# Query and key band loads spread over three places, gate-logit transposes moved one projection later, and unused helpers removed

A Trainium2 kernel in raw Bass, reviewed for correctness before it was run.

## The reference

~~~python
import numpy as np
import jax
import jax.numpy as jnp
def _softmax(x, axis=-1):
    return jax.nn.softmax(x, axis=axis)
def _gelu(x):
    return jax.nn.gelu(x, approximate=True)
def _silu(x):
    return jax.nn.silu(x)
def _sigmoid(x):
    return jax.nn.sigmoid(x)
def _layernorm(x, axis=-1, eps=1e-05):
    m = jnp.mean(x, axis=axis, keepdims=True)
    v = jnp.var(x, axis=axis, keepdims=True)
    return (x - m) / jnp.sqrt(v + eps)
def _scatter_add(tgt, idx, src, axis=0):
    return tgt.at[idx].add(src)
def _segment_sum(src, seg, n):
    return jax.ops.segment_sum(src, seg, n)
kernel_name = 'mk_conv_seq_d1_conv_nchw256_r2_a9ddb2'
def setup_inputs(seed: int=0):
    np.random.seed(seed)
    _w = jnp.asarray
    def _rec_inputs():
        import jax
        import jax.numpy as jnp
        _gk = jax.random.key(seed)
        x = -0.0009896 + 1 * jax.random.normal(jax.random.fold_in(_gk, 1), (2, 128, 56, 56), jnp.float32)
        return x
    x = _rec_inputs()
    def _L0_conv_setup():
        import jax, jax.numpy as jnp
        import numpy as np
        from jax import lax
        DIM, HEADS, BS, TOPK, WIN = (128, 8, 8, 4, 7)
        HID = 2 * DIM
        B, H, W = (2, 56, 56)
        def _lin(x, w, b=None):
            y = jnp.einsum('...c,oc->...o', x, w)
            return y if b is None else y + b
        def _ln(x, w, b, eps=1e-06):
            mu = jnp.mean(x, -1, keepdims=True)
            var = jnp.mean((x - mu) ** 2, -1, keepdims=True)
            return (x - mu) * lax.rsqrt(var + eps) * w + b
        def _mha(Q, K, V, wq_w, wq_b, wk_w, wk_b, wv_w, wv_b, p_w, p_b):
            Bq, Nq, C = Q.shape
            h, d = (HEADS, C // HEADS)
            scale = d ** (-0.5)
            q = _lin(Q, wq_w, wq_b).reshape(Bq, Nq, h, d)
            k = _lin(K, wk_w, wk_b).reshape(Bq, -1, h, d)
            v = _lin(V, wv_w, wv_b).reshape(Bq, -1, h, d)
            attn = jax.nn.softmax(jnp.einsum('bnhd,bmhd->bhnm', q, k) * scale, axis=-1)
            out = jnp.einsum('bhnm,bmhd->bnhd', attn, v).reshape(Bq, Nq, C)
            return _lin(out, p_w, p_b)
        def _forward(x, pos_w, pos_b, n1_w, n1_b, n2_w, n2_b, wq_w, wq_b, wk_w, wk_b, wv_w, wv_b, pj_w, pj_b, s1_w, s1_b, s2_w, s2_b, g_w, g_b, pin_w, dw_w, pout_w):
            Bx, C, Hx, Wx = x.shape
            pos = lax.conv_general_dilated(x, pos_w, (1, 1), 'SAME', dimension_numbers=('NCHW', 'OIHW', 'NCHW'), feature_group_count=C)
            x = x + pos + pos_b[None, :, None, None] * 0 + pos_b[None, :, None, None]
            feat = jnp.transpose(x, (0, 2, 3, 1))
            Nq = Hx * Wx
            Q = feat.reshape(Bx, Nq, C)
            nH, nW = (Hx // BS, Wx // BS)
            nB = nH * nW
            blk = feat.reshape(Bx, nH, BS, nW, BS, C).transpose(0, 1, 3, 2, 4, 5)
            blk = blk.reshape(Bx, nB, BS * BS, C).mean(axis=2)
            hsc = jax.nn.gelu(_lin(blk, s1_w, s1_b), approximate=False)
            scores = _lin(hsc, s2_w, s2_b)[..., 0]
            topk = min(TOPK, nB)
            _, idx = lax.top_k(scores, topk)
            K_sel = jnp.take_along_axis(blk, idx[:, :, None], axis=1)
            y_cmp = _mha(Q, blk, blk, wq_w[0], wq_b[0], wk_w[0], wk_b[0], wv_w[0], wv_b[0], pj_w[0], pj_b[0])
            y_sel = _mha(Q, K_sel, K_sel, wq_w[1], wq_b[1], wk_w[1], wk_b[1], wv_w[1], wv_b[1], pj_w[1], pj_b[1])
            pad = WIN // 2
            padded = jnp.pad(feat, ((0, 0), (pad, pad), (pad, pad), (0, 0)), mode='edge')
            patches = jnp.stack([padded[:, dy:dy + Hx, dx:dx + Wx, :] for dy in range(WIN) for dx in range(WIN)], axis=3)
            patches = patches.reshape(Bx, Nq, WIN * WIN, C)
            h, d = (HEADS, C // HEADS)
            scale = d ** (-0.5)
            q = _lin(Q, wq_w[2], wq_b[2]).reshape(Bx, Nq, h, d)
            k = _lin(patches, wk_w[2], wk_b[2]).reshape(Bx, Nq, WIN * WIN, h, d)
            v = _lin(patches, wv_w[2], wv_b[2]).reshape(Bx, Nq, WIN * WIN, h, d)
            attn = jax.nn.softmax(jnp.einsum('bnhd,bnwhd->bnhw', q, k) * scale, axis=-1)
            y_win = jnp.einsum('bnhw,bnwhd->bnhd', attn, v).reshape(Bx, Nq, C)
            y_win = _lin(y_win, pj_w[2], pj_b[2])
            qn = _ln(Q, n1_w, n1_b)
            g = jax.nn.softmax(_lin(qn, g_w, g_b), axis=-1)
            y = g[..., 0:1] * y_cmp + g[..., 1:2] * y_sel + g[..., 2:3] * y_win + Q
            ym = y.reshape(Bx, Hx, Wx, C)
            t = _lin(ym, pin_w)
            t = lax.conv_general_dilated(t, dw_w, (1, 1), 'SAME', dimension_numbers=('NHWC', 'HWIO', 'NHWC'), feature_group_count=2 * HID)
            x1, x2 = jnp.split(t, 2, axis=-1)
            mlp = _lin(jax.nn.gelu(x1, approximate=False) * x2, pout_w)
            ym = _ln(ym + mlp, n2_w, n2_b)
            return jnp.transpose(ym, (0, 3, 1, 2))
        key = jax.random.key(seed)
        ks = jax.random.split(key, 16)
        s = 0.02
        C = DIM
        inp = {'x': jax.random.normal(ks[0], (B, C, H, W), jnp.float32), 'pos_w': jax.random.normal(ks[1], (C, 1, 3, 3), jnp.float32) * s, 'pos_b': jnp.zeros((C,), jnp.float32), 'n1_w': jnp.ones((C,), jnp.float32), 'n1_b': jnp.zeros((C,), jnp.float32), 'n2_w': jnp.ones((C,), jnp.float32), 'n2_b': jnp.zeros((C,), jnp.float32), 'wq_w': jax.random.normal(ks[2], (3, C, C), jnp.float32) * s, 'wq_b': jnp.zeros((3, C), jnp.float32), 'wk_w': jax.random.normal(ks[3], (3, C, C), jnp.float32) * s, 'wk_b': jnp.zeros((3, C), jnp.float32), 'wv_w': jax.random.normal(ks[4], (3, C, C), jnp.float32) * s, 'wv_b': jnp.zeros((3, C), jnp.float32), 'pj_w': jax.random.normal(ks[5], (3, C, C), jnp.float32) * s, 'pj_b': jnp.zeros((3, C), jnp.float32), 's1_w': jax.random.normal(ks[6], (C // 2, C), jnp.float32) * s, 's1_b': jnp.zeros((C // 2,), jnp.float32), 's2_w': jax.random.normal(ks[7], (1, C // 2), jnp.float32) * s, 's2_b': jnp.zeros((1,), jnp.float32), 'g_w': jax.random.normal(ks[8], (3, C), jnp.float32) * s, 'g_b': jnp.zeros((3,), jnp.float32), 'pin_w': jax.random.normal(ks[9], (2 * HID, C), jnp.float32) * s, 'dw_w': jax.random.normal(ks[10], (3, 3, 1, 2 * HID), jnp.float32) * s, 'pout_w': jax.random.normal(ks[11], (C, HID), jnp.float32) * s}
        return inp
    _L0_conv_all = _L0_conv_setup()
    _L0_conv_in = {k: v for k, v in _L0_conv_all.items() if k in ('pos_w', 'pos_b', 'n1_w', 'n1_b', 'n2_w', 'n2_b', 'wq_w', 'wq_b', 'wk_w', 'wk_b', 'wv_w', 'wv_b', 'pj_w', 'pj_b', 's1_w', 's1_b', 's2_w', 's2_b', 'g_w', 'g_b', 'pin_w', 'dw_w', 'pout_w')}
    del _L0_conv_all
    return {'x': x, 'L0_conv_pos_w': _L0_conv_in['pos_w'], 'L0_conv_pos_b': _L0_conv_in['pos_b'], 'L0_conv_n1_w': _L0_conv_in['n1_w'], 'L0_conv_n1_b': _L0_conv_in['n1_b'], 'L0_conv_n2_w': _L0_conv_in['n2_w'], 'L0_conv_n2_b': _L0_conv_in['n2_b'], 'L0_conv_wq_w': _L0_conv_in['wq_w'], 'L0_conv_wq_b': _L0_conv_in['wq_b'], 'L0_conv_wk_w': _L0_conv_in['wk_w'], 'L0_conv_wk_b': _L0_conv_in['wk_b'], 'L0_conv_wv_w': _L0_conv_in['wv_w'], 'L0_conv_wv_b': _L0_conv_in['wv_b'], 'L0_conv_pj_w': _L0_conv_in['pj_w'], 'L0_conv_pj_b': _L0_conv_in['pj_b'], 'L0_conv_s1_w': _L0_conv_in['s1_w'], 'L0_conv_s1_b': _L0_conv_in['s1_b'], 'L0_conv_s2_w': _L0_conv_in['s2_w'], 'L0_conv_s2_b': _L0_conv_in['s2_b'], 'L0_conv_g_w': _L0_conv_in['g_w'], 'L0_conv_g_b': _L0_conv_in['g_b'], 'L0_conv_pin_w': _L0_conv_in['pin_w'], 'L0_conv_dw_w': _L0_conv_in['dw_w'], 'L0_conv_pout_w': _L0_conv_in['pout_w']}
def reference(x, L0_conv_pos_w, L0_conv_pos_b, L0_conv_n1_w, L0_conv_n1_b, L0_conv_n2_w, L0_conv_n2_b, L0_conv_wq_w, L0_conv_wq_b, L0_conv_wk_w, L0_conv_wk_b, L0_conv_wv_w, L0_conv_wv_b, L0_conv_pj_w, L0_conv_pj_b, L0_conv_s1_w, L0_conv_s1_b, L0_conv_s2_w, L0_conv_s2_b, L0_conv_g_w, L0_conv_g_b, L0_conv_pin_w, L0_conv_dw_w, L0_conv_pout_w):
    import jax
    import jax.numpy as jnp
    def _L0_conv_ref(x, pos_w, pos_b, n1_w, n1_b, n2_w, n2_b, wq_w, wq_b, wk_w, wk_b, wv_w, wv_b, pj_w, pj_b, s1_w, s1_b, s2_w, s2_b, g_w, g_b, pin_w, dw_w, pout_w):
        import jax, jax.numpy as jnp
        import numpy as np
        from jax import lax
        DIM, HEADS, BS, TOPK, WIN = (128, 8, 8, 4, 7)
        HID = 2 * DIM
        B, H, W = (2, 56, 56)
        def _lin(x, w, b=None):
            y = jnp.einsum('...c,oc->...o', x, w)
            return y if b is None else y + b
        def _ln(x, w, b, eps=1e-06):
            mu = jnp.mean(x, -1, keepdims=True)
            var = jnp.mean((x - mu) ** 2, -1, keepdims=True)
            return (x - mu) * lax.rsqrt(var + eps) * w + b
        def _mha(Q, K, V, wq_w, wq_b, wk_w, wk_b, wv_w, wv_b, p_w, p_b):
            Bq, Nq, C = Q.shape
            h, d = (HEADS, C // HEADS)
            scale = d ** (-0.5)
            q = _lin(Q, wq_w, wq_b).reshape(Bq, Nq, h, d)
            k = _lin(K, wk_w, wk_b).reshape(Bq, -1, h, d)
            v = _lin(V, wv_w, wv_b).reshape(Bq, -1, h, d)
            attn = jax.nn.softmax(jnp.einsum('bnhd,bmhd->bhnm', q, k) * scale, axis=-1)
            out = jnp.einsum('bhnm,bmhd->bnhd', attn, v).reshape(Bq, Nq, C)
            return _lin(out, p_w, p_b)
        def _forward(x, pos_w, pos_b, n1_w, n1_b, n2_w, n2_b, wq_w, wq_b, wk_w, wk_b, wv_w, wv_b, pj_w, pj_b, s1_w, s1_b, s2_w, s2_b, g_w, g_b, pin_w, dw_w, pout_w):
            Bx, C, Hx, Wx = x.shape
            pos = lax.conv_general_dilated(x, pos_w, (1, 1), 'SAME', dimension_numbers=('NCHW', 'OIHW', 'NCHW'), feature_group_count=C)
            x = x + pos + pos_b[None, :, None, None] * 0 + pos_b[None, :, None, None]
            feat = jnp.transpose(x, (0, 2, 3, 1))
            Nq = Hx * Wx
            Q = feat.reshape(Bx, Nq, C)
            nH, nW = (Hx // BS, Wx // BS)
            nB = nH * nW
            blk = feat.reshape(Bx, nH, BS, nW, BS, C).transpose(0, 1, 3, 2, 4, 5)
            blk = blk.reshape(Bx, nB, BS * BS, C).mean(axis=2)
            hsc = jax.nn.gelu(_lin(blk, s1_w, s1_b), approximate=False)
            scores = _lin(hsc, s2_w, s2_b)[..., 0]
            topk = min(TOPK, nB)
            _, idx = lax.top_k(scores, topk)
            K_sel = jnp.take_along_axis(blk, idx[:, :, None], axis=1)
            y_cmp = _mha(Q, blk, blk, wq_w[0], wq_b[0], wk_w[0], wk_b[0], wv_w[0], wv_b[0], pj_w[0], pj_b[0])
            y_sel = _mha(Q, K_sel, K_sel, wq_w[1], wq_b[1], wk_w[1], wk_b[1], wv_w[1], wv_b[1], pj_w[1], pj_b[1])
            pad = WIN // 2
            padded = jnp.pad(feat, ((0, 0), (pad, pad), (pad, pad), (0, 0)), mode='edge')
            patches = jnp.stack([padded[:, dy:dy + Hx, dx:dx + Wx, :] for dy in range(WIN) for dx in range(WIN)], axis=3)
            patches = patches.reshape(Bx, Nq, WIN * WIN, C)
            h, d = (HEADS, C // HEADS)
            scale = d ** (-0.5)
            q = _lin(Q, wq_w[2], wq_b[2]).reshape(Bx, Nq, h, d)
            k = _lin(patches, wk_w[2], wk_b[2]).reshape(Bx, Nq, WIN * WIN, h, d)
            v = _lin(patches, wv_w[2], wv_b[2]).reshape(Bx, Nq, WIN * WIN, h, d)
            attn = jax.nn.softmax(jnp.einsum('bnhd,bnwhd->bnhw', q, k) * scale, axis=-1)
            y_win = jnp.einsum('bnhw,bnwhd->bnhd', attn, v).reshape(Bx, Nq, C)
            y_win = _lin(y_win, pj_w[2], pj_b[2])
            qn = _ln(Q, n1_w, n1_b)
            g = jax.nn.softmax(_lin(qn, g_w, g_b), axis=-1)
            y = g[..., 0:1] * y_cmp + g[..., 1:2] * y_sel + g[..., 2:3] * y_win + Q
            ym = y.reshape(Bx, Hx, Wx, C)
            t = _lin(ym, pin_w)
            t = lax.conv_general_dilated(t, dw_w, (1, 1), 'SAME', dimension_numbers=('NHWC', 'HWIO', 'NHWC'), feature_group_count=2 * HID)
            x1, x2 = jnp.split(t, 2, axis=-1)
            mlp = _lin(jax.nn.gelu(x1, approximate=False) * x2, pout_w)
            ym = _ln(ym + mlp, n2_w, n2_b)
            return jnp.transpose(ym, (0, 3, 1, 2))
        return _forward(x, pos_w, pos_b, n1_w, n1_b, n2_w, n2_b, wq_w, wq_b, wk_w, wk_b, wv_w, wv_b, pj_w, pj_b, s1_w, s1_b, s2_w, s2_b, g_w, g_b, pin_w, dw_w, pout_w)
    def _gn(v, G=32, eps=1e-05):
        B_, C_, H_, W_ = v.shape
        g = v.reshape(B_, G, C_ // G, H_, W_)
        m = jnp.mean(g, axis=(2, 3, 4), keepdims=True)
        s = jnp.var(g, axis=(2, 3, 4), keepdims=True)
        return ((g - m) / jnp.sqrt(s + eps)).reshape(v.shape)
    def _ln_c(v, eps=1e-06):
        m = jnp.mean(v, axis=1, keepdims=True)
        s = jnp.var(v, axis=1, keepdims=True)
        return (v - m) / jnp.sqrt(s + eps)
    def _ln_t(v, eps=1e-05):
        m = jnp.mean(v, axis=-1, keepdims=True)
        s = jnp.var(v, axis=-1, keepdims=True)
        return (v - m) / jnp.sqrt(s + eps)
    def _to_tokens(v):
        B_, C_, H_, W_ = v.shape
        return v.reshape(B_, C_, H_ * W_).transpose(0, 2, 1)
    def _from_tokens(t, like):
        B_, C_, H_, W_ = like.shape
        return t.transpose(0, 2, 1).reshape(B_, C_, H_, W_)
    x = _L0_conv_ref(x, L0_conv_pos_w, L0_conv_pos_b, L0_conv_n1_w, L0_conv_n1_b, L0_conv_n2_w, L0_conv_n2_b, L0_conv_wq_w, L0_conv_wq_b, L0_conv_wk_w, L0_conv_wk_b, L0_conv_wv_w, L0_conv_wv_b, L0_conv_pj_w, L0_conv_pj_b, L0_conv_s1_w, L0_conv_s1_b, L0_conv_s2_w, L0_conv_s2_b, L0_conv_g_w, L0_conv_g_b, L0_conv_pin_w, L0_conv_dw_w, L0_conv_pout_w)
    return x
_drawn_inputs = setup_inputs
def setup_inputs(seed=0):
    import zlib
    import numpy as np
    out = dict(_drawn_inputs(seed))
    spreads = {'L0_conv_pos_b': (0.0, 0.1),
     'L0_conv_n1_w': (1.0, 0.6),
     'L0_conv_n1_b': (0.0, 0.8),
     'L0_conv_n2_w': (1.0, 0.2),
     'L0_conv_n2_b': (0.0, 0.1),
     'L0_conv_wq_b': (0.0, 0.8),
     'L0_conv_wk_b': (0.0, 0.8),
     'L0_conv_wv_b': (0.0, 0.602),
     'L0_conv_pj_b': (0.0, 0.1),
     'L0_conv_s1_b': (0.0, 0.8),
     'L0_conv_g_b': (0.0, 0.8)}
    factors = {'L0_conv_wq_w': 8.0,
     'L0_conv_wk_w': 8.0,
     'L0_conv_wv_w': 8.0,
     'L0_conv_pj_w': 4.095,
     'L0_conv_s1_w': 8.0,
     'L0_conv_s2_w': 8.0,
     'L0_conv_g_w': 5.748,
     'L0_conv_pin_w': 8.0,
     'L0_conv_dw_w': 8.0,
     'L0_conv_pout_w': 8.0}
    for name, (base, spread) in spreads.items():
        noise = np.random.default_rng([zlib.crc32(name.encode()), seed]).standard_normal(out[name].shape)
        drawn = base * np.exp(spread * noise) if base else spread * noise
        out[name] = jnp.asarray(drawn.astype(out[name].dtype))
    for name, factor in factors.items():
        out[name] = (out[name] * factor).astype(out[name].dtype)
    return out
~~~

## The kernel before

This version passed the check below.

Parts that the change does not touch are left out, as marked.

~~~python
from contextlib import ExitStack
import numpy as np
import concourse.bass as bass
from concourse import mybir
F32 = mybir.dt.float32
BF16 = mybir.dt.bfloat16
U32 = mybir.dt.uint32
ALU = mybir.AluOpType
ACT = mybir.ActivationFunctionType
AX = mybir.AxisListType
ds = bass.ds
C = 128
IMAGES = 2
SIDE = 56
PIX = SIDE * SIDE
HEADS, DH = 8, 16
BLOCK = 8
NBS = SIDE // BLOCK
NBLK = NBS * NBS
TOPK = 4
WIN = 7
PAD = WIN // 2
PSIDE = SIDE + 2 * PAD
PPIX = PSIDE * PSIDE
BANDS = SIDE // BLOCK
BAND = BLOCK * SIDE
SUBC = 7
SUB = BLOCK * SUBC
SUBS = SIDE // SUBC
TILE = 2 * SUB
TILES = SUBS // 2
KROWS = BLOCK + WIN - 1
KCOLS = SUBC + WIN - 1
HCOLS = (7, KCOLS - 7)
HKEYS = [n * KROWS for n in HCOLS]
KEYS = max(HKEYS)
KBAND = KROWS * PSIDE
TCOLS = 2 * SUBC + WIN - 1
PAIRS = HEADS // 2
VH = DH + 1
VROW = HEADS * VH
QUAD = 32
KC = 2 * NBLK + 2 * TOPK
SC = PAIRS * KC
SLOT = (1, 0, 2)
TERMS = ((0, 1), (0, 0), (1, 1), (1, 0), (2, 0), (0, 2))
MASK0 = len(TERMS) * DH
SHIFT0 = 126
HID = 2 * C
RING = 4
URING = 9
SCALE = float(DH) ** -0.5
EPS = 1e-6
BIG = 2.0 ** 99
WNAMES = ("wq0", "wq1", "wq2", "wk0", "wk1", "wk2", "wv0", "wv1", "wv2", "pj0", "pj1")
WCOL = {n: C * k for k, n in enumerate(WNAMES)}
# ... lines 57 to 60 left out
NW = WCOL["pj2"] + 2 * C
V_POSW, V_POSB, V_N1W, V_N1B, V_N2W, V_N2B, V_BQ, V_BK, V_DW, V_S1B, V_S2, V_GW = 0, 9, 10, 11, 12, 13, 14, 17, 20, 56, 57, 58
NV = 61
R_BV, R_GB, R_S2B, NR = 0, 3 * C, 3 * C + 3, 3 * C + 4
CI, CH, CVM, CIO, CM, CD, CG, CE = 0, 128, 136, 204, 205, 208, 336, 464
NC32 = CE + SC
TAPS = [(dy, dx) for dy in (-1, 0, 1) for dx in (-1, 0, 1)]
SIDE_TAPS = [t for t in range(9) if t != 4]
# ... lines 69 to 103 left out
def build(nc, x, wts, vecs, rows, pjb, dwr, c32, cmask, out):
    ctx = ExitStack()
    with ctx:
        def sb(name, shape, dt=F32, stack=ctx):
            return stack.enter_context(nc.sbuf_tensor(name, shape, dt))
        sems = {}
        def sem(name):
            if name not in sems:
                sems[name] = ctx.enter_context(nc.semaphore(name))
            return sems[name]
        q_dram = nc.dram_tensor("q_parts", [3, C, IMAGES, PIX], BF16, kind="Internal").ap()
        k_dram = nc.dram_tensor("k_parts", [3, C, IMAGES, BANDS * KBAND], BF16, kind="Internal").ap()
        v_dram = nc.dram_tensor("v_rows", [IMAGES, PSIDE, PSIDE, VROW], F32, kind="Internal").ap()
        v_flat = v_dram.rearrange("i r c v -> i (r c) v")
        PS = ctx.enter_context(nc.psum_tensor("banks", [128, 8, 512], F32))
        W = sb("W", [128, NW])
# ... lines 120 to 127 left out
        X = sb("X", [128, IMAGES, PIX])
        G = sb("G", [TILE, IMAGES, BANDS, 12, 4])
        c1 = sb("c1", [128, 8])
        att = ctx.enter_context(ExitStack())
        FP = sb("FP", [128, IMAGES, PSIDE, PSIDE], F32, att)
        XT = sb("XT", [128, IMAGES, PIX], F32, att)
        GB = FP[:].rearrange("p i r c -> p (i r c)")[:, 0:IMAGES * PIX].rearrange("p (i n) -> p i n", i=IMAGES)
        early = ctx.enter_context(ExitStack())
        XH = sb("XH", [128, IMAGES, PIX], BF16, early)
        XL = sb("XL", [128, IMAGES, PIX], BF16, early)
# ... lines 138 to 141 left out
        ES = [sb(f"ES{m}", [35, SC], BF16, early) for m in range(IMAGES)]
        VB = [sb(f"VB{m}", [KC, PAIRS, 68], F32, early) for m in range(IMAGES)]
# ... lines 144 to 146 left out
        with ExitStack() as s1:
# ... lines 148 to 155 left out
            R = sb("R", [128, IMAGES, KC], F32, s1)
            k0 = sb("k0", [128, NBLK], F32, s1)
            k1 = sb("k1", [128, TOPK], F32, s1)
            KM = sb("KM", [128, PAIRS, KC], F32, s1)
# ... lines 160 to 175 left out
            NG = IMAGES * BANDS * 12
            gst = sb("gst", [TILE, NG], F32, s1)
            gmx = sb("gmx", [TILE, NG], F32, s1)
        with ExitStack() as s2:
# ... lines 180 to 182 left out
            MV = [sb(f"MV{n}", [35, TILE], BF16, s2) for n in range(2)]
            PC = [sb(f"PC{n}", [KC, PAIRS * TILE], F32, s2) for n in range(2)]
# ... lines 185 to 189 left out
        with ExitStack() as s3:
            K = [sb(f"K{m}", [128, HEADS * KBAND + 64], BF16, s3) for m in range(IMAGES)]
            Q = [sb(f"Q{m}", [128, HEADS, BAND], BF16, s3) for m in range(IMAGES)]
            Vw = [sb(f"Vw{n}", [KEYS, 2, VROW], F32, s3) for n in range(4)]
            P = [sb(f"P{n}", [KEYS, HEADS * SUB], F32, s3) for n in range(4)]
# ... lines 195 to 197 left out
            OB = [sb(f"OB{n}", [128, 2, BAND], F32, s3) for n in range(2)]
            SR = [sb(f"SR{n}", [HEADS * SUBS, SUB], F32, s3) for n in range(2)]
            RB = [sb(f"RB{n}", [4, 2, BAND], F32, s3) for n in range(2)]
            ON = [sb(f"ON{n}", [128, 2, BAND], F32, s3) for n in range(2)]
# ... lines 202 to 204 left out
        with ExitStack() as s4:
            T = [sb(f"T{n}", [128, PIX], F32, s4) for n in range(2)]
            AC = [sb(f"AC{n}", [128, PIX], F32, s4) for n in range(3)]
            U = [sb(f"U{n}", [128, URING, BAND], F32, s4) for n in range(2)]
            YP = sb("YP", [128, IMAGES, SIDE + 2, SIDE + 2], F32, s4)
            WT = sb("WT", [128, 9, HID], F32, s4)
            zc = [sb(f"zc{n}", [128, BAND], F32, s4) for n in range(2)]
            zq = [sb(f"zq{n}", [128, BAND], F32, s4) for n in range(2)]
            sd = [sb(f"sd{n}", [128, BAND], F32, s4) for n in range(2)]
            zo = [sb(f"zo{n}", [128, BAND], F32, s4) for n in range(2)]
        def w(name, n=C, off=0):
            return W[:, WCOL[name] + off:WCOL[name] + off + n]
        def v(col, n=1, p=128):
            return vec[0:p, col:col + n]
        LOADS = 6
        block = ctx.enter_context(nc.Block())
        pjobs = [(m, "k", h * KBAND // 2, KBAND // 2) for m in range(IMAGES) for h in range(2 * BANDS)]
        pjobs += [(m, "q", b * BAND, BAND) for m in range(IMAGES) for b in range(BANDS)]
        NPJ = len(pjobs)
        vjobs = [(m, g, min(4, 31 - 4 * g)) for m in range(IMAGES) for g in range(8)]
        NVJ = len(vjobs)
        gjobs = [(m, b) for m in range(IMAGES) for b in range(BANDS)]
        NGJ = len(gjobs)
        assert NPJ == 3 * NGJ
        VPLACES = sorted([3 * k + 1 for k in range(NGJ)] + [2, 5])
        assert len(VPLACES) == NVJ
        PEB = 5
        PBANKS = (5, 6, 3)
        CT = IMAGES * BANDS * TILES
        CB = IMAGES * TILES
        CLAG = 5
        def each_tile(i, last, emit):
            for k in range(CLAG if last else CB):
                emit(i, k)
        def at(i, k, lag, per, total):
            turn, place = divmod(k - lag, per)
            if isinstance(i, int):
                n = per * i + k - lag
                if n < 0 or n >= total:
                    return None
            return per * i + (k - lag), i + turn, place
        def run_loop(eng, body, turns, tail):
            body(0, False)
            with eng.Fori(1, turns) as i:
                body(i, False)
            if tail:
                body(turns, True)
        STEPJ = 2 * SUBS
        WB = IMAGES * STEPJ
        WTOT = WB * BANDS
        NTAIL = 8
        LEAD = 8
        def pa_jobs(k):
            jobs = [("A", k + LEAD)]
            if k % 4 == 1:
                jobs.append(("S", (k + 3) // 4))
            if k % 16 == 10:
                jobs.append(("D", (k - 26) // 16))
            if k % 16 == 15:
                jobs.append(("Y", (k - 31) // 16))
            return jobs
        PER = {"A": WB, "S": WB // 4, "D": WB // 16, "Y": WB // 16}
        TOT = {"A": WTOT, "S": WTOT // 4, "D": WTOT // 16, "Y": WTOT // 16}
        def pa_real(kind, i, n):
            a = PER[kind] * i + n
            return 0 <= a < TOT[kind]
        PAPER = sum(len(pa_jobs(k)) for k in range(WB))
        assert PAPER % 2 == 0
        PRE = LEAD
        pa_table, used, local = {}, {0: 0, 1: 0}, -sum(len(pa_jobs(k)) for k in range(-PRE, 0))
        done = 0
        for q in range(-PRE, WB * (BANDS + 1)):
            for kind, n in pa_jobs(q):
                if pa_real(kind, 0, n):
# ... lines 279 to 282 left out
        def pa_list(i, ks):
            res = []
            for k in ks:
                for kind, n in pa_jobs(k):
                    if not isinstance(i, int):
                        slot, before, last_use = pa_table[WB + k, kind]
                        assert last_use == before - 1
                        res.append((k, kind, n, slot, PAPER * i + (before - PAPER), PAPER * i + (last_use - PAPER)))
                    elif (i * WB + k, kind) in pa_table:
                        res.append((k, kind, n, *pa_table[i * WB + k, kind]))
            return res
        def turn_of(i, n, per):
            d, r = divmod(n, per)
            return i + d, r
        def window_places(i, kind):
            if kind == "head":
                return range(-PRE, 0)
            return range(0, NTAIL + 16) if kind == "tail" else range(0, WB)
        def run_window(eng, body):
            body(0, range(-PRE, WB))
            with eng.Fori(1, BANDS - 1) as i:
                body(i, range(0, WB))
            body(BANDS - 1, range(0, WB))
            body(BANDS, range(0, 28))
        ZB = IMAGES * BANDS
        UNITS = 2 * ZB
        PINS = {0: [(0, 0), (0, 1)], 5: [(1, 0)], 14: [(1, 1)]}
        ACID = {(0, 0): 0, (0, 1): 1, (1, 0): 2, (1, 1): 0}
        ZSTEP = {15 + z: z for z in range(UNITS - 15)}
        ZLAST = UNITS - 15
        ZSTEPS = ZB + 3
        GELUS = {8: 0, 21: 1}
        def wjob(i, n, per=WB, total=WTOT):
            if isinstance(i, int) and not 0 <= per * i + n < total:
                return None
            t, r = turn_of(i, n, per)
            return per * i + n, t, r
        def kband(i, img):
            return (i, img)
        @block.sync
        def _(sp):
            sp.dma_start(vec[:], vecs).then_inc(sem("vec_loaded"), 16)
            sp.dma_start(X[:, 0, :], x[0]).then_inc(sem("x0_loaded"), 16)
            sp.dma_start(cst[:], c32).then_inc(sem("cst_loaded"), 16)
            sp.dma_start(X[:, 1, :], x[1]).then_inc(sem("x1_loaded"), 16)
            sp.dma_start(W[:], wts).then_inc(sem("loaded"), 16)
            sp.dma_start(row[:], rows).then_inc(sem("loaded"), 16)
            sp.dma_start(pjrow[:], pjb).then_inc(sem("loaded"), 16)
            for n, (m, which, at0, cols) in enumerate(pjobs):
                if n in VPLACES:
                    j = VPLACES.index(n)
                    vm, g, k = vjobs[j]
                    sp.wait_ge(sem("v_ready"), j + 1)
                    dst = v_flat[vm, 496 * g:496 * g + 124 * k, :].rearrange("(t p) v -> p t v", p=124)
                    sp.dma_start(dst, vst[j % 2][:, 0:k, :]).then_inc(sem(f"v_stored{j % 2}"), 16)
                sp.wait_ge(sem("parts_ready"), n + 1)
                dst = (k_dram if which == "k" else q_dram)[:, :, m, at0:at0 + cols]
                sp.dma_start(dst.rearrange("t c n -> c t n"), pk[n % RING][:, :, 0:cols]).then_inc(sem(f"parts_stored{n % RING}"), 16)
            sp.wait_ge(sem("c_added"), CT)
            for n in range(RING):
                sp.wait_ge(sem(f"parts_stored{n}"), 16 * len(range(n, NPJ, RING)))
            for n in range(2):
                sp.wait_ge(sem(f"v_stored{n}"), 16 * (NVJ // 2))
            sp.dma_start(stage[96:128, :], cmask).then_inc(sem("stage_loaded"), 16)
            def load_band(i, img):
                done = sem(f"band_loaded{img}")
                kb, qb = ds(i * KBAND, KBAND), ds(i * BAND, BAND)
                kd = K[img][:, 0:HEADS * KBAND].rearrange("p (h n) -> p h n", h=HEADS)
                for t, (a, b) in enumerate(TERMS):
                    if t % 2 == 0:
                        src = k_dram[SLOT[b]:SLOT[b] + 2, :, img, kb].rearrange("t (d h) n -> (t d) h n", h=HEADS)
                        sp.dma_start(kd[DH * t:DH * (t + 2), :, :], src).then_inc(done, 16)
                    sp.dma_start(Q[img][DH * t:DH * (t + 1), :, :], q_dram[SLOT[a], :, img, qb].rearrange("(d h) n -> d h n", h=HEADS)).then_inc(done, 16)
            def body(i, ks):
                smax = {k: before for k, kind, n, slot, before, last_use in pa_list(i, range(ks.start, ks.stop)) if kind == "S"}
                for k in ks:
                    if k - 1 in smax:
                        s = wjob(i, (k + 2) // 4, WB // 4, WTOT // 4)
                        if s is not None:
                            num, t, r = s
                            img, c = divmod(r, TILES)
                            if isinstance(num, int) and num == TILES:
                                sp.wait_ge(sem("stacks1"), 2)
                            sp.wait_ge(sem("w_slot_read"), smax[k - 1] + 1)
                            dst = Q[img][SHIFT0:SHIFT0 + 2, :, c * TILE:(c + 1) * TILE]
                            sp.dma_start(dst, nT[r % 2][:]).then_inc(sem(f"w_shift{r % 2}"), 16)
                    if k % 2 == 0:
                        s = wjob(i, k // 2 + 2, WB // 2, WTOT // 2)
                        if s is not None:
                            num, t, r = s
                            img, c = divmod(r, SUBS)
                            old = wjob(i, k // 2 - 2, WB // 2, WTOT // 2)
                            if old is not None:
                                sp.wait_ge(sem("w_products"), 2 * old[0] + 2)
# ... lines 377 to 380 left out
                    if k % 16 == 3:
                        s = wjob(i, (k - 19) // 16, 2, 2 * BANDS)
                        if s is not None:
                            num, t, r = s
                            sp.wait_ge(sem("w_out"), SUBS * num + SUBS)
                            sp.dma_start(SR[r][:], OB[r][DH:128:QUAD, :, :]).then_inc(sem(f"w_sums{r}"), 16)
                    if k % 16 == 7:
                        s = wjob(i, (k - 23) // 16, 2, 2 * BANDS)
                        if s is not None:
                            num, t, r = s
                            sp.wait_ge(sem("w_recip"), num + 1)
                            sp.dma_start(RB[r][:], SR[r][:]).then_inc(sem(f"w_recips{r}"), 16)
                    if k % 16 == 0:
                        nj = wjob(i, k // 16 + 1, 2, 2 * BANDS)
                        if nj is not None:
                            prev = wjob(i, k - 1)
                            if prev is not None:
                                sp.wait_ge(sem("w_scores"), prev[0] + 1)
                            load_band(nj[1], nj[2])
            load_band(0, 0)
            sp.wait_ge(sem("stacks0"), 2)
            run_window(sp, body)
            sp.wait_ge(sem("w_y"), 2 * BANDS)
            sp.dma_start(WT[:].rearrange("p t o -> p (t o)"), bc(dwr, [128, 9 * HID])).then_inc(sem("taps_loaded"), 16)
            for n in range(IMAGES * BANDS):
                m, b = divmod(n, BANDS)
                sp.wait_ge(sem("z_ready"), n + 1)
                sp.dma_start(out[m, :, b * BAND:(b + 1) * BAND], zo[n % 2][:]).then_inc(sem(f"z_stored{n % 2}"), 16)
# ... lines 409 to 411 left out
        def _(pool):
# ... lines 413 to 418 left out
            for m in range(IMAGES):
                if m == 0:
                    pool.wait_ge(sem("conv_done"), 1)
                else:
                    pool.wait_ge(sem("pos_read"), PEB)
                    pool.wait_ge(sem("conv_last"), 1)
# ... lines 425 to 430 left out
            for n, (m, which, at0, cols) in enumerate(pjobs):
# ... lines 432 to 434 left out
                if n % 3 == 2:
                    gm, b = gjobs[n // 3]
                    pool.wait_ge(sem("high"), gm + 1)
                    cols = slice(b * BAND, (b + 1) * BAND)
                    g.tensor_tensor(XL[:, gm, cols], XT[:, gm, cols], XH[:, gm, cols], ALU.subtract).then_inc(sem("split"), 1)
            pool.wait_ge(sem("setup_done"), 2)
            for n in range(RING):
                pool.wait_ge(sem(f"parts_stored{n}"), 16 * len(range(n, NPJ, RING)))
            for n in range(2):
                pool.wait_ge(sem(f"v_stored{n}"), 16 * (NVJ // 2))
# ... lines 445 to 462 left out
        def _(pe):
# ... lines 464 to 513 left out
                mm(a4[:, :, 2 * NBLK:KC], w("wq1"), KM[:, :, 2 * NBLK:KC], start=True, stop=True)
                mm(b4[:, :, 0:2 * NBLK], bq35[:, 0, :], KM[:, :, 0:2 * NBLK], start=True, stop=True)
                mm(b4[:, :, 2 * NBLK:KC], bq35[:, 1, :], KM[:, :, 2 * NBLK:KC], start=True, stop=True).then_inc(sem("p_fold"), 1)
            mm(bank(4, 124, C), ones[0:1, 0:124], row[0:1, 2 * C:3 * C], start=True, stop=True)
            mm(bank(4, TILE, 3, 256), n1rep[:], v(V_GW, 3), start=True, stop=False)
            mm(bank(4, TILE, 3, 256), ones[0:1, 0:TILE], row[0:1, R_GB:R_GB + 3], start=False, stop=True).then_inc(sem("p_rows"), 1)
            pe.wait_ge(sem("padded"), 4)
            pe.wait_ge(sem("tile_order"), IMAGES * BANDS)
            pe.wait_ge(sem("rows_read"), 1)
            for n, (m, which, at0, cols) in enumerate(pjobs):
                if n >= 3:
                    pe.wait_ge(sem("proj_read"), n - 2)
                if which == "k":
                    b, h = divmod(at0 // (KBAND // 2), 2)
                    src = FP[:, m, BLOCK * b:BLOCK * b + KROWS, PSIDE // 2 * h:PSIDE // 2 * (h + 1)].rearrange("p r c -> p c r")
                    dst = bank(PBANKS[n % 3], C, cols).rearrange("p (c r) -> p c r", r=KROWS)
                else:
                    src, dst = xt(m)[:, at0:at0 + cols], bank(PBANKS[n % 3], C, cols)
                mm(dst, w("wk2" if which == "k" else "wq2"), src, start=True, stop=True).then_inc(sem("proj"), 1)
                if n in VPLACES:
                    j = VPLACES.index(n)
                    vm, g, k = vjobs[j]
                    if j >= 1:
# ... lines 537 to 540 left out
                    last.then_inc(sem("vals"), 1)
                q, step = divmod(n, 3)
                gm, b = gjobs[q]
                if step == 0:
                    if q >= 1:
                        pe.wait_ge(sem("g_centred"), q)
                    mm(bank(0, C, BAND), meanw[:], xt(gm)[:, b * BAND:(b + 1) * BAND], start=True, stop=True).then_inc(sem("g_mean"), 1)
                if step == 1:
                    pe.wait_ge(sem("g_square"), q + 1)
                    pe.wait_ge(sem("g_centred"), q + 1)
                    if q >= 1:
                        pe.wait_ge(sem("g_logits_read"), q)
                    mm(bank(1, 4, BAND), gl[:, 0, :], xc[q % 2][:], start=True, stop=False)
                    mm(bank(1, 4, BAND), gl[:, 1, :], sq[q % 2][:], start=False, stop=True).then_inc(sem("g_logits"), 1)
                if step == 2:
                    pe.wait_ge(sem("g_logits_read"), q + 1)
                    if q >= 1:
                        pe.wait_ge(sem("g_stored"), q)
                    for s in range(SUBS):
                        tr(bank(2, TILE, 4, 4 * s), ls2[q % 2][:, s, :, :].rearrange("p a n -> p (a n)"), ident[0:4, 0:4])
                    for s in range(TILES):
                        last = tr(bank(2, TILE, 4, 32 + 4 * s), ls[q % 2][:, s * TILE:(s + 1) * TILE], ident[0:4, 0:4])
                    last.then_inc(sem("g_byquery"), 1)
            pe.wait_ge(sem("split"), NGJ)
            pe.wait_ge(sem("c_consts"), 3)
            pe.wait_ge(sem("gates"), 1)
            def c_body(i, tail):
                for k in range(CLAG if tail else CB):
                    a = at(i, k, 0, CB, CT)
                    if a:
                        num, t, r = a
                        img, c = divmod(r, TILES)
                        if not (isinstance(num, int) and num < 2):
                            pe.wait_ge(sem("c_maxed"), num - 1)
                        xs = ds(t * BAND + c * TILE, TILE)
# ... lines 576 to 579 left out
                        mm(s, cst35[:], ES[img][:], start=False, stop=True).then_inc(sem("c_sa"), 1)
                    a = at(i, k, 1, CB, CT)
                    if a:
                        num, t, r = a
                        pe.wait_ge(sem("c_shift"), num + 1)
                        if not (isinstance(num, int) and num < 1):
                            pe.wait_ge(sem("c_shift_used"), num)
                        tr(PS[0:32, 2, 0:TILE // 2].bitcast(BF16), nmb[r % 2][:], identb[:]).then_inc(sem("c_shiftT"), 1)
                    a = at(i, k, 2, CB, CT)
                    if a:
                        num, t, r = a
# ... lines 591 to 610 left out
                    if a:
# ... lines 612 to 615 left out
                        for ty in range(2):
                            tr(bank(6, C, TILE, TILE * ty), oc[r % 2][:, C * ty:C * (ty + 1)], ident[0:TILE, 0:TILE])
                        tr(bank(6, 3, TILE, 2 * TILE), oc[r % 2][:, 256:259], ident[0:TILE, 0:TILE]).then_inc(sem("c_tr"), 1)
                    a = at(i, k, 5, CB, CT)
                    if a:
# ... lines 621 to 635 left out
            def w_body(i, ks):
                lst = pa_list(i, ks)
                for k in ks:
# ... lines 639 to 642 left out
                    for _, kind, n, slot, before, last_use in mine:
                        if kind == "A":
                            num, t, r = wjob(i, n)
                            img, q = divmod(r, STEPJ)
                            c, hp = divmod(q, 4)
                            if q == 0:
                                pe.wait_ge(sem(f"band_loaded{img}"), (t + 1) * (16 * 3 * len(TERMS) // 2))
                                if isinstance(num, int) and num == STEPJ:
                                    pe.wait_ge(sem("stacks1"), 2)
                            slot_free(last_use)
# ... lines 653 to 657 left out
                        if kind == "S":
                            num, t, r = wjob(i, n, WB // 4, WTOT // 4)
                            pe.wait_ge(sem("w_split"), num + 1)
                            slot_free(last_use)
                            dst = PS[0:2 * HEADS, 2 * slot, 0:TILE // 2].bitcast(BF16)
                            tr(dst, wnb[r % 2][:].rearrange("p a h -> p (a h)"), identb[:]).then_inc(sem("w_slot"), 1)
                    jb = wjob(i, k)
                    if jb:
                        num, t, r = jb
                        img, q = divmod(r, STEPJ)
                        c, h2 = divmod(q, 2)
                        if q % 4 == 0:
                            tl = (num // 4) if isinstance(num, int) else (t * (WB // 4) + r // 4)
                            par = (r // 4) % 2
                            pe.wait_ge(sem(f"w_shift{par}"), (t * (WB // 8) + (r // 8) + 1) * 16)
                        if not (isinstance(num, int) and num < 2):
                            pe.wait_ge(sem("w_exp"), num - 1)
                        for h in range(HEADS):
                            first = h * KBAND + (SUBC * c + HCOLS[0] * h2) * KROWS
                            last = mm(PS[:, 4 + r % 2, h * SUB:(h + 1) * SUB], K[img][:, first:first + 128],
                                      Q[img][:, h, c * SUB:(c + 1) * SUB], start=True, stop=True)
                        last.then_inc(sem("w_scores"), 1)
                    jb = wjob(i, k - 2)
                    if jb:
                        num, t, r = jb
                        s = r // 2
                        pe.wait_ge(sem("w_exp"), num + 1)
                        if r % 2 == 0:
                            pe.wait_ge(sem(f"w_values{s % 4}"), (t * (WB // 8) + s // 4 + 1) * 32)
                            if not (isinstance(num, int) and num < 4):
                                pe.wait_ge(sem("w_out"), t * (WB // 2) + s - 1)
                        for h in range(HEADS):
                            u, b = divmod(h, 4)
                            last = mm(PS[QUAD * b:QUAD * b + VH, 6 + s % 2, u * SUB:(u + 1) * SUB], Vw[s % 4][0:HKEYS[r % 2], r % 2, VH * h:VH * (h + 1)],
                                      P[r % 4][0:HKEYS[r % 2], SUB * h:SUB * (h + 1)], start=(r % 2 == 0 and u == 0),
                                      stop=(r % 2 == 1), skip_group_check=True)
                        last.then_inc(sem("w_products"), 1)
                    for _, kind, n, slot, before, last_use in mine:
                        if kind == "D":
                            num, t, r = wjob(i, n, 2, 2 * BANDS)
                            pe.wait_ge(sem(f"w_recips{r}"), 16 * (t + 1))
                            slot_free(last_use)
# ... lines 700 to 760 left out
        def _(act):
# ... lines 762 to 765 left out
            for t in range(9):
                a(diag[:, t, :], cst[:, CI:CI + C], ACT.Copy, scale=c1[:, 0:1] if t == 4 else v(V_POSW + t)).then_inc(sem("diag"), 1)
            def tile_order(m):
                for b in range(BANDS):
# ... lines 770 to 789 left out
            for n, (m, which, at0, cols) in enumerate(pjobs):
# ... lines 791 to 800 left out
                if step == 0:
# ... lines 802 to 804 left out
                    a(sq[q % 2][:], xc[q % 2][:], ACT.Square).then_inc(sem("g_square"), 1)
            act.wait_ge(sem("g_stored"), NGJ)
            g4 = G[:].rearrange("p i b s k -> p (i b s) k")
            a(gst[:], g4[:, :, 3], ACT.Sqrt, bias=epsc[0:TILE, :]).then_inc(sem("g_std"), 1)
            act.wait_ge(sem("g_shifted"), 1)
            a(g4[:, :, 0:3], g4[:, :, 0:3], ACT.Exp).then_inc(sem("g_exp"), 1)
            def c_body(i, tail):
                for k in range(CLAG if tail else CB):
                    s = at(i, k, 2, CB, CT)
# ... lines 814 to 905 left out
        def _(dve):
# ... lines 907 to 1000 left out
            for n in range(NPJ + 1):
                if n < NPJ:
# ... lines 1003 to 1009 left out
                    gm, b = gjobs[q]
                    if step == 0:
                        dve.wait_ge(sem("g_mean"), q + 1)
                        if q >= 2:
                            dve.wait_ge(sem("g_logits"), q - 1)
                        ve.tensor_tensor(xc[q % 2][:], xt(gm)[:, b * BAND:(b + 1) * BAND], PS[:, 0, 0:BAND], ALU.subtract).then_inc(sem("g_centred"), 1)
                if n >= 1:
                    cols = pjobs[n - 1][3]
                    dve.wait_ge(sem("residual"), n)
                    ve.tensor_copy(pk[(n - 1) % RING][:, SLOT[1], 0:cols], pr[(n - 1) % 3][:, 0:cols]).then_inc(sem("second_part"), 1)
                if n < NPJ:
                    if n in VPLACES:
                        j = VPLACES.index(n)
                        vm, g, k = vjobs[j]
                        dve.wait_ge(sem("vals"), j + 1)
# ... lines 1025 to 1027 left out
                        i0 = PS[0:124, 7, 0:C * k].rearrange("p (t d) -> p t d", d=DH)
                        for t in range(k):
                            last = ve.tensor_tensor(o[:, HEADS * t:HEADS * (t + 1), :], i0[:, HEADS * t:HEADS * (t + 1), :],
                                                    BV2[:].rearrange("p (j d) -> p j d", j=HEADS), ALU.add)
                        last.then_inc(sem("v_ready"), 1)
                    if step == 1:
                        dve.wait_ge(sem("g_logits"), q + 1)
                        ve.tensor_copy(ls[q % 2][:], PS[0:4, 1, 0:BAND])
                        ve.tensor_copy(ls2[q % 2][:], bc(PS[0:4, 1, 0:BAND].rearrange("p (s n) -> p s n", n=SUB).unsqueeze(2), [4, SUBS, 2, SUB])).then_inc(sem("g_logits_read"), 1)
                    if step == 2:
                        dve.wait_ge(sem("g_byquery"), q + 1)
                        ve.tensor_copy(G[:, gm, b, :, :], PS[0:TILE, 2, 0:48].rearrange("p (s k) -> p s k", k=4)).then_inc(sem("g_stored"), 1)
            g4 = G[:].rearrange("p i b s k -> p (i b s) k")
            g3 = g4[:, :, 0:3]
            dve.wait_ge(sem("g_stored"), NGJ)
            dve.wait_ge(sem("g_std"), 1)
            link(ve.reciprocal(gst[:], gst[:]))
            link(ve.tensor_tensor(g3, g3, bc(gst[:].unsqueeze(2), [TILE, NG, 3]), ALU.mult))
            link(ve.tensor_tensor(g3, g3, bc(cg[:].unsqueeze(1), [TILE, NG, 3]), ALU.add))
            link(ve.tensor_reduce(gmx[:], g3, AX.X, ALU.max))
            ve.tensor_tensor(g3, g3, bc(gmx[:].unsqueeze(2), [TILE, NG, 3]), ALU.subtract).then_inc(sem("g_shifted"), 1)
# ... lines 1049 to 1053 left out
            ve.memset(c1[:, 7:8], 0.0).then_inc(sem("setup_done"), 2)
            def c_body(i, tail):
                for k in range(CLAG if tail else CB):
                    s = at(i, k, 0, CB, CT)
                    if s:
                        num, t, r = s
                        dve.wait_ge(sem("c_sa"), num + 1)
                        if not (isinstance(num, int) and num < 1):
                            dve.wait_ge(sem("c_shift"), num)
                        s4 = PS[0:TILE, r % 2, 0:SC].rearrange("p (j k) -> p j k", j=PAIRS)
# ... lines 1064 to 1081 left out
                    if s:
# ... lines 1083 to 1095 left out
                        dve.wait_ge(sem("c_gated"), 2 * num + 2)
                        ve.tensor_scalar(oc[r % 2][:, 256:259], G[:, img, ds(t, 1), 8 + c, 0:3].rearrange("p a k -> p (a k)") if not isinstance(t, int) else G[:, img, t, 8 + c, 0:3], 1.0, None, ALU.mult).then_inc(sem("c_gcol"), 1)
                        dve.wait_ge(sem("c_gcol"), num + 1)
                        for ty in range(2):
# ... lines 1100 to 1118 left out
            def w_body(i, ks):
                lst = pa_list(i, ks)
                for k in ks:
                    mine = [e for e in lst if e[0] == k]
                    def paj(kinds):
                        for _, kind, n, slot, before, last_use in mine:
# ... lines 1125 to 1127 left out
                            if kind == "A":
                                num, t, r = wjob(i, n)
                                tl, hp = divmod(r, 4)
                                if hp == 0 and not (isinstance(num, int) and num < 8):
                                    dve.wait_ge(sem("w_split"), t * (WB // 4) + tl - 1)
                                src = PS[0:TILE, 2 * slot:2 * slot + 2, 0:KROWS * TCOLS]
                                ve.tensor_reduce(wn[tl % 2][:, 2 * hp:2 * hp + 2], src, AX.X, ALU.max, negate=True).then_inc(sem("w_slot_read"), 1)
                                if hp == 3:
                                    dve.wait_ge(sem("w_slot_read"), before + 1)
                                    if not (isinstance(num, int) and num < 8):
                                        dve.wait_ge(sem("w_slot"), before - 5)
                                    ve.tensor_copy(wnb[tl % 2][:, 0, :], wn[tl % 2][:]).then_inc(sem("w_high"), 1)
                                    dve.wait_ge(sem("w_high"), t * (WB // 4) + tl + 1)
                                    ve.tensor_tensor(wnb[tl % 2][:, 1, :], wn[tl % 2][:], wnb[tl % 2][:, 0, :], ALU.subtract).then_inc(sem("w_split"), 1)
                            if kind == "S":
                                num, t, r = wjob(i, n, WB // 4, WTOT // 4)
                                if not (isinstance(num, int) and num < 2):
                                    dve.wait_ge(sem(f"w_shift{r % 2}"), (t * (WB // 8) + r // 2) * 16)
                                src = PS[0:2 * HEADS, 2 * slot, 0:TILE // 2].bitcast(BF16)
                                ve.tensor_copy(nT[r % 2][:], src).then_inc(sem("w_slot_read"), 1)
                            if kind == "D":
                                num, t, r = wjob(i, n, 2, 2 * BANDS)
                                if not (isinstance(num, int) and num < 2):
                                    dve.wait_ge(sem("w_y"), num - 1)
                                dve.wait_ge(sem("w_out"), SUBS * num + SUBS)
                                ve.tensor_tensor(ON[r][:], OB[r][:], PS[:, 2 * slot:2 * slot + 2, 0:BAND], ALU.mult).then_inc(sem("w_norm"), 1)
                                dve.wait_ge(sem("w_norm"), num + 1)
                                ve.memset(c1[0:1, 5:6], 0.0).then_inc(sem("w_slot_read"), 1)
                            if kind == "Y":
# ... lines 1157 to 1162 left out
                                dve.wait_ge(sem("w_slot_read"), before + 1)
                                ve.tensor_tensor(o, yt[:].rearrange("p (s r c) -> p s r c", s=SUBS, c=SUBC), xs, ALU.add).then_inc(sem("w_y"), 1)
                    if k % 16 == 7:
                        s = wjob(i, (k - 23) // 16, 2, 2 * BANDS)
# ... lines 1167 to 1206 left out
            PRODUCTS = {0: [0, 1, 2, 3], 4: [4], 7: [5, 6]}
# ... lines 1208 to 1230 left out
_OUT = (IMAGES, C, SIDE, SIDE)
def kernel(**inputs):
# ... lines 1233 to 1260 left out
    args = {n: nc.dram_tensor(f"in_{n}", t.shape, mybir.dt.from_np(t.dtype), kind="ExternalInput").ap() for n, t in arrays.items()}
    out = nc.dram_tensor("out_y", (IMAGES, C, PIX), F32, kind="ExternalOutput").ap()
# ... lines 1263 to 1266 left out
~~~

## The change

The window phase used to issue all nine load DMAs for the next image band at a single place of the sync engine's program. The load now goes out in three groups of three, at places 0, 1 and 3 of each sixteen, so that smaller transfers in between do not queue behind one burst. In the projection phase, the gate-logit transposes and their copy into `G` move from step 2 of a gate job to step 0 of the next, which gives the vector engine time to produce `ls` and `ls2` before TensorE needs them. Names that are no longer used are deleted.

~~~diff
--- before.py
+++ after.py
@@ -215,9 +215,8 @@
         def w(name, n=C, off=0):
             return W[:, WCOL[name] + off:WCOL[name] + off + n]
         def v(col, n=1, p=128):
             return vec[0:p, col:col + n]
-        LOADS = 6
         block = ctx.enter_context(nc.Block())
         pjobs = [(m, "k", h * KBAND // 2, KBAND // 2) for m in range(IMAGES) for h in range(2 * BANDS)]
         pjobs += [(m, "q", b * BAND, BAND) for m in range(IMAGES) for b in range(BANDS)]
         NPJ = len(pjobs)
@@ -232,11 +231,8 @@
         PBANKS = (5, 6, 3)
         CT = IMAGES * BANDS * TILES
         CB = IMAGES * TILES
         CLAG = 5
-        def each_tile(i, last, emit):
-            for k in range(CLAG if last else CB):
-                emit(i, k)
         def at(i, k, lag, per, total):
             turn, place = divmod(k - lag, per)
             if isinstance(i, int):
                 n = per * i + k - lag
@@ -251,10 +247,10 @@
                 body(turns, True)
         STEPJ = 2 * SUBS
         WB = IMAGES * STEPJ
         WTOT = WB * BANDS
-        NTAIL = 8
         LEAD = 8
+        LOAD_PLACES = (0, 1, 3)
         def pa_jobs(k):
             jobs = [("A", k + LEAD)]
             if k % 4 == 1:
                 jobs.append(("S", (k + 3) // 4))
@@ -293,12 +289,8 @@
             return res
         def turn_of(i, n, per):
             d, r = divmod(n, per)
             return i + d, r
-        def window_places(i, kind):
-            if kind == "head":
-                return range(-PRE, 0)
-            return range(0, NTAIL + 16) if kind == "tail" else range(0, WB)
         def run_window(eng, body):
             body(0, range(-PRE, WB))
             with eng.Fori(1, BANDS - 1) as i:
                 body(i, range(0, WB))
@@ -316,10 +308,8 @@
             if isinstance(i, int) and not 0 <= per * i + n < total:
                 return None
             t, r = turn_of(i, n, per)
             return per * i + n, t, r
-        def kband(i, img):
-            return (i, img)
         @block.sync
         def _(sp):
             sp.dma_start(vec[:], vecs).then_inc(sem("vec_loaded"), 16)
             sp.dma_start(X[:, 0, :], x[0]).then_inc(sem("x0_loaded"), 16)
@@ -343,13 +333,15 @@
                 sp.wait_ge(sem(f"parts_stored{n}"), 16 * len(range(n, NPJ, RING)))
             for n in range(2):
                 sp.wait_ge(sem(f"v_stored{n}"), 16 * (NVJ // 2))
             sp.dma_start(stage[96:128, :], cmask).then_inc(sem("stage_loaded"), 16)
-            def load_band(i, img):
+            def load_band(i, img, pairs=range(len(TERMS) // 2)):
                 done = sem(f"band_loaded{img}")
                 kb, qb = ds(i * KBAND, KBAND), ds(i * BAND, BAND)
                 kd = K[img][:, 0:HEADS * KBAND].rearrange("p (h n) -> p h n", h=HEADS)
                 for t, (a, b) in enumerate(TERMS):
+                    if t // 2 not in pairs:
+                        continue
                     if t % 2 == 0:
                         src = k_dram[SLOT[b]:SLOT[b] + 2, :, img, kb].rearrange("t (d h) n -> (t d) h n", h=HEADS)
                         sp.dma_start(kd[DH * t:DH * (t + 2), :, :], src).then_inc(done, 16)
                     sp.dma_start(Q[img][DH * t:DH * (t + 1), :, :], q_dram[SLOT[a], :, img, qb].rearrange("(d h) n -> d h n", h=HEADS)).then_inc(done, 16)
@@ -389,15 +381,15 @@
                         if s is not None:
                             num, t, r = s
                             sp.wait_ge(sem("w_recip"), num + 1)
                             sp.dma_start(RB[r][:], SR[r][:]).then_inc(sem(f"w_recips{r}"), 16)
-                    if k % 16 == 0:
+                    if k % 16 in LOAD_PLACES:
                         nj = wjob(i, k // 16 + 1, 2, 2 * BANDS)
                         if nj is not None:
-                            prev = wjob(i, k - 1)
+                            prev = wjob(i, k // 16 * 16 - 1)
                             if prev is not None:
                                 sp.wait_ge(sem("w_scores"), prev[0] + 1)
-                            load_band(nj[1], nj[2])
+                            load_band(nj[1], nj[2], [LOAD_PLACES.index(k % 16)])
             load_band(0, 0)
             sp.wait_ge(sem("stacks0"), 2)
             run_window(sp, body)
             sp.wait_ge(sem("w_y"), 2 * BANDS)
@@ -519,8 +511,17 @@
             mm(bank(4, TILE, 3, 256), ones[0:1, 0:TILE], row[0:1, R_GB:R_GB + 3], start=False, stop=True).then_inc(sem("p_rows"), 1)
             pe.wait_ge(sem("padded"), 4)
             pe.wait_ge(sem("tile_order"), IMAGES * BANDS)
             pe.wait_ge(sem("rows_read"), 1)
+            def by_query(q):
+                pe.wait_ge(sem("g_logits_read"), q + 1)
+                if q >= 1:
+                    pe.wait_ge(sem("g_stored"), q)
+                for s in range(SUBS):
+                    tr(bank(2, TILE, 4, 4 * s), ls2[q % 2][:, s, :, :].rearrange("p a n -> p (a n)"), ident[0:4, 0:4])
+                for s in range(TILES):
+                    last = tr(bank(2, TILE, 4, 32 + 4 * s), ls[q % 2][:, s * TILE:(s + 1) * TILE], ident[0:4, 0:4])
+                last.then_inc(sem("g_byquery"), 1)
             for n, (m, which, at0, cols) in enumerate(pjobs):
                 if n >= 3:
                     pe.wait_ge(sem("proj_read"), n - 2)
                 if which == "k":
@@ -551,17 +552,11 @@
                     if q >= 1:
                         pe.wait_ge(sem("g_logits_read"), q)
                     mm(bank(1, 4, BAND), gl[:, 0, :], xc[q % 2][:], start=True, stop=False)
                     mm(bank(1, 4, BAND), gl[:, 1, :], sq[q % 2][:], start=False, stop=True).then_inc(sem("g_logits"), 1)
-                if step == 2:
-                    pe.wait_ge(sem("g_logits_read"), q + 1)
-                    if q >= 1:
-                        pe.wait_ge(sem("g_stored"), q)
-                    for s in range(SUBS):
-                        tr(bank(2, TILE, 4, 4 * s), ls2[q % 2][:, s, :, :].rearrange("p a n -> p (a n)"), ident[0:4, 0:4])
-                    for s in range(TILES):
-                        last = tr(bank(2, TILE, 4, 32 + 4 * s), ls[q % 2][:, s * TILE:(s + 1) * TILE], ident[0:4, 0:4])
-                    last.then_inc(sem("g_byquery"), 1)
+                if step == 0 and q >= 1:
+                    by_query(q - 1)
+            by_query(NGJ - 1)
             pe.wait_ge(sem("split"), NGJ)
             pe.wait_ge(sem("c_consts"), 3)
             pe.wait_ge(sem("gates"), 1)
             def c_body(i, tail):
@@ -666,9 +661,8 @@
                         num, t, r = jb
                         img, q = divmod(r, STEPJ)
                         c, h2 = divmod(q, 2)
                         if q % 4 == 0:
-                            tl = (num // 4) if isinstance(num, int) else (t * (WB // 4) + r // 4)
                             par = (r // 4) % 2
                             pe.wait_ge(sem(f"w_shift{par}"), (t * (WB // 8) + (r // 8) + 1) * 16)
                         if not (isinstance(num, int) and num < 2):
                             pe.wait_ge(sem("w_exp"), num - 1)
@@ -1033,11 +1027,12 @@
                     if step == 1:
                         dve.wait_ge(sem("g_logits"), q + 1)
                         ve.tensor_copy(ls[q % 2][:], PS[0:4, 1, 0:BAND])
                         ve.tensor_copy(ls2[q % 2][:], bc(PS[0:4, 1, 0:BAND].rearrange("p (s n) -> p s n", n=SUB).unsqueeze(2), [4, SUBS, 2, SUB])).then_inc(sem("g_logits_read"), 1)
-                    if step == 2:
-                        dve.wait_ge(sem("g_byquery"), q + 1)
-                        ve.tensor_copy(G[:, gm, b, :, :], PS[0:TILE, 2, 0:48].rearrange("p (s k) -> p s k", k=4)).then_inc(sem("g_stored"), 1)
+                if n % 3 == 0 and n >= 3:
+                    gm, b = gjobs[n // 3 - 1]
+                    dve.wait_ge(sem("g_byquery"), n // 3)
+                    ve.tensor_copy(G[:, gm, b, :, :], PS[0:TILE, 2, 0:48].rearrange("p (s k) -> p s k", k=4)).then_inc(sem("g_stored"), 1)
             g4 = G[:].rearrange("p i b s k -> p (i b s) k")
             g3 = g4[:, :, 0:3]
             dve.wait_ge(sem("g_stored"), NGJ)
             dve.wait_ge(sem("g_std"), 1)
~~~

## The check

The check is the build for the chip, then a run in the instruction-level simulator with its race detector on. The run must end, and the outputs must be finite and agree with the reference within bounds. The ways it can end:

A. it passes
B. a data race: two accesses to the same memory (SBUF, PSUM or DRAM) that nothing orders, a PSUM bank conflict among them
C. a semaphore race: a wait that different increments can meet, or an increment or clear that is not ordered with a wait and can change what the wait sees
D. deadlock or hang: instructions wait on each other for ever, whether the build finds the cycle, the simulator stops, or the run times out
E. NaN or inf turns up in an output or on the way
F. wrong values: finite, but they differ from the reference by more than the check allows
G. a read of memory that was never written or still holds another tile's data, or an access out of bounds
H. the build refuses the kernel: no space, an operand or instruction that the hardware rules do not allow, or a check of the builder such as low-precision accumulation
I. the chip stops the program with an error

## The review, before the run

**Split band load, counts.** `TERMS` has six entries, so pairs 0, 1 and 2 each issue one K and two Q DMAs. Three groups give 9 × 16 = 144, and PE waits `(t + 1) * (16 * 3 * len(TERMS) // 2)` = 144(t+1). The first `load_band(0, 0)` uses the default `pairs` and gives the full 144. Negative places -8..-1 map to 8..15 mod 16, so none matches. At turn 6, k=16 gives job 14 of 14, hence None. In the tail, the job numbers are 15 and 16, also None. All three groups of one load compute the same `k // 16 + 1`, hence the same band and image.

**Split band load, overwrite of K and Q.** Each group waits `w_scores` for `k // 16 * 16 - 1`. That is 32i at places 0, 1, 3 and 32i+16 at 16, 17, 19: the last score of the image whose buffer is replaced. The look-ahead "A" reads of the old band precede those scores in PE order. The shift DMA writes rows 126–127 and the load writes rows 0–95, so they are disjoint. The next band's increments cannot come before PE's wait, because they follow scores that PE issues after that wait.

**Split band load, deadlock.** This deserves the least trust. The third group now sits behind sync's waits at k=1..3. PE needs it at k=8, where A number 16 has q==0.
- At k=2, the shift waits for the S job read at place 1.
- At k=2, the value load waits for products of sub −1, which PE issues by place 1 (lag 2).
- At k=3, `w_out` must reach 16i. Its last products are also PE place 1.

None visibly needs PE place 8. PE's scores at step 8 already depended on sync reaching k=6, so sync had to clear k=3 by about then anyway. The evacuation code that raises `w_out` is left out and cannot be checked line by line.

**Moved transposes, order.** PE at n=3q runs `by_query(q - 1)`, which waits `g_logits_read` ≥ q (DVE at n=3q−2) and `g_stored` ≥ q−1 (DVE at the end of n=3q−3). DVE at n=3q waits `g_byquery` ≥ q, raised by PE at n=3q. Before that, in the same trip, PE waits only on `g_centred` q and `proj_read` n−2. None comes from DVE's new wait, so there is no cycle. PE step 1 needs `g_centred` q+1, which DVE raises before its new wait.

**Moved transposes, last job.** `by_query(NGJ - 1)` follows the PE loop. The DVE loop runs to n=NPJ=3·NGJ, and the new copy lies outside `if n < NPJ`, so it executes with index NGJ−1. The total of `g_stored` stays NGJ, which ACT and DVE await.

**Buffers.** `ls[q%2]` and `ls2[q%2]` are rewritten at DVE n=3q+1. Their old reader is `by_query(q-2)`, whose count q−1 DVE awaited at n=3q−3. Two buffers suffice. PSUM bank 2 is rewritten only after `g_stored`, and read only after `g_byquery`. Projection uses banks 5, 6, 3; values use 7; the means and logits use 0 and 1. The first bank 2 write of `c_body` comes after PE's `gates` wait; the increment is hidden, but it should follow DVE's wait for all `g_stored`. Later buffers that share memory with `ls` should be written only after `g_shifted`, `gates` or `setup_done`, all past the last transpose.

**Names.** In the DVE loop `gm, b` are reassigned at the end of a trip and set again before use. `last` in `by_query` is local. `LOADS`, `each_tile`, `NTAIL`, `window_places`, `kband` and PE's score-branch `tl` have no visible surviving use; hidden lines leave a little build risk.

**Numerics, shapes.** The operations, operands and layouts are the same; only their places change.

Chances: A 93%, B 2%, C 1%, D 2%, E 0%, F 0.5%, G 0.5%, H 1%, I 0%.

Forecast: A.

## The result

The version passed the check.

## Which parts matter

Each of these was run through the same check:

- the change without its part at lines 219 to 238 (from `LOADS = 6`) of the kernel before: passed the check
- the change without its part at lines 523 to 563 (from `for n, (m, which, at0, cols) in enumerate(pjobs):`) of the kernel before: passed the check
- the change without its part at lines 670 to 1039 (from `tl = (num // 4) if isinstance(num, int) else (t * (WB // 4) + r // 4)`) of the kernel before: passed the check

## Why

**Split load, count.** `TERMS` has six entries, so each of three pairs issues one K and two Q DMAs. Three groups add 9 × 16 = 144. PE still waits for `(t + 1) * (16 * 3 * len(TERMS) // 2)`, which is 144(t + 1), so it starts only when all three groups have landed. Dropping one entry of `LOAD_PLACES` would leave 96 per load and hold PE there for ever (not run).

**Split load, overwrite.** From the second load of each image on, every group of a load waits for the same score, through `prev = wjob(i, k // 16 * 16 - 1)`. For the first sixteen places of turn i this gives `w_scores` 32i, and for the second sixteen 32i + 16. That is the last score of the image whose K and Q are replaced. The look-ahead reads of that band stand earlier in PE's program. The load writes rows 0 to 95, and the shift DMA writes rows 126 and 127.

**Split load, order of waits.** PE's "A" job at place 8 has number 16 in turn 0, with `q == 0`, and needs the whole load. The last group stands at sync place 3.
- At place 2, the shift needs the slot read of the "S" job that PE issues at place 1.
- At place 2, sync also needs products up to count 32i. PE issues these at place 1, because products lag by two places.
- At place 3, sync needs `w_out` 16i, whose last products are also from PE place 1.

None of these waits, as printed, needs PE to pass place 8. A last group at place 10 would break this. Sync would first wait there for the slot read of the "S" job of place 9 and for product count 8, both of which need PE at place 9, while PE stands at place 8 waiting for the load (not run). The code that raises `w_out` is left out, but from turn 1 on, where sync has this wait, PE itself waits for `w_out` 16i before its products at place 4. A `w_out` 16i that needed PE at place 8 would already have hung the kernel before, which passed.

**Moved transposes.** PE's `by_query(q - 1)` now stands at n = 3q, and DVE's copy at the end of n = 3q. PE needs `g_logits_read` q (DVE, n = 3q − 2) and `g_stored` q − 1 (DVE, n = 3q − 3). DVE needs `g_byquery` q, raised by PE in the same trip. The waits PE meets first, `proj_read` and `g_centred`, do not need that copy.

The left-out runs show slack here. With PE's part left out, the transposes stay at n = 3q + 2 and the copy comes at n = 3q + 3; it passed. With the DVE part left out, DVE waits at n = 3q + 2 for transposes PE issues at n = 3q + 3; it also passed, because PE can reach them without that copy. The two moves need not be made together.

**Last job.** `by_query(NGJ - 1)` after PE's loop pairs with DVE's extra trip n = NPJ, because the new copy lies outside `if n < NPJ`. Moving the copy inside that test would end `g_stored` at NGJ − 1, and ACT and DVE, which wait for NGJ, would hang (not run).

**Buffers.** `ls` and `ls2` are rewritten at DVE n = 3q + 1. The older reader of the same half is job q − 2, whose `g_byquery` DVE awaited at n = 3q − 3. In the projection loop PE rewrites bank 2 only after `g_stored`.

**Removed names.** Restoring `LOADS` and `each_tile`, or restoring `tl` together with the old DVE copy, passes too.

The split load has no run with it left out; it is in the whole version and in all three left-out runs, and all of them passed. No run shows whether either move saves time.

## On a chip

The Trainium skill's "DMA: Bandwidth & Descriptors" says only the full count of a DMA semaphore shows that data has landed. The nine DMAs that share `band_loaded` are awaited by their full total, so the code respects that. Nothing shown is a run on a chip, so the timing there, and any gain from spreading the load, is open.

## The review in hindsight

The forecast was right. The deciding step was listing what sync now waits for between place 0 and the third load group, and finding the "S" job and the products behind those waits at PE place 1, before PE needs the load at place 8. For the moved transposes it was listing PE's waits ahead of `by_query(q - 1)` and finding none that depends on DVE's copy in the same trip.

One argument was loose. The review said that PE's scores at step 8 already needed sync at k=6, so sync had to clear k=3 "by about then anyway". In PE's program the "A" job of step 8 stands before the scores of step 8, so those scores say nothing about a `w_out` that depends on that "A" job. A printed line does: from turn 1 on PE waits for `w_out` 16i before its products at place 4, so such a `w_out` would already have hung the kernel before. The review did not use that line; it said that the code that raises `w_out` is left out and ranked the place as least trusted.

The review treated the two halves of the move as one. It could have tried each half alone on paper, and would have found both orders free of a cycle, as the runs show.

## What to carry to other kernels

When one burst of DMAs is split over later places of an engine's program, list every wait that now stands between the first and last group, and check that none needs the consumer to pass the point where it waits for the load. Keep the overwrite guard of each group tied to the same last reader, and the total of increments equal to the old count. When a pipeline step moves to the next trip, check that its last job still runs on both engines, after the loop or in an extra trip.
